# A change to a kernel

A Trainium2 kernel in raw Bass. Each change is traced through the code before it is run; then its result is given, and at the end why.

## The inputs

From the reference program:

~~~python
kernel_name = 'mk_vit_tower_postln_d1_tok_img1024_r4_8a078d'
~~~

The reference program's inputs, by name, type and shape:

~~~text
x: float32 [16, 3, 96, 96]
L0_tok_W: float32 [768, 256]
L0_attn_ln1_g: float32 [256]
L0_attn_ln1_b: float32 [256]
L0_attn_Wqkv: float32 [256, 768]
L0_attn_bqkv: float32 [768]
L0_attn_Wo: float32 [256, 256]
L0_attn_bo: float32 [256]
L0_attn_ln2_g: float32 [256]
L0_attn_ln2_b: float32 [256]
L0_attn_W1: float32 [256, 1024]
L0_attn_b1: float32 [1024]
L0_attn_W2: float32 [1024, 256]
L0_attn_b2: float32 [256]
L0_ffn_W1: float32 [8, 256, 1024]
L0_ffn_b1: float32 [8, 1024]
L0_ffn_W2: float32 [8, 1024, 256]
L0_ffn_b2: float32 [8, 256]
L0_ffn_Wr: float32 [256, 8]
L0_ffn_br: float32 [8]
~~~

## The kernel

This version passes the check below. Parts that the changes do not touch are left out, as marked.

~~~python
from contextlib import ExitStack
import numpy as np
import concourse.bass as bass
from concourse.bass import ds
from concourse import mybir
ALU = mybir.AluOpType
ACT = mybir.ActivationFunctionType
F32 = mybir.dt.float32
BF16 = mybir.dt.bfloat16
FP16 = mybir.dt.float16
I32 = mybir.dt.int32
AX = mybir.AxisListType.X
P = 128
IMGS, SEQ, D, H, HD = 16, 36, 256, 16, 16
TOK = IMGS * SEQ
KT = D // P
TILES = [(t, min(P, TOK - t)) for t in range(0, TOK, P)]
NT = len(TILES)
PATCH_K = 3 * 16 * 16 // P
F = 1024
FT = F // P
E = 8
PAIRS = IMGS // 2
EARLY_IMGS = 2 * P // SEQ // 2 * 2
HG = 2
HP = H // HG
PW = 2 * SEQ
VW = HG * HD
PARTS = ((0, 2 * P), (2 * P, TOK))
LATE = NT - 2
SL = 32
HALF = 64
PER = 2
LW = 96
CAP = PER * SL
KEPT = 2
GP = P // SL
FG = F // GP
FIXED = E * PER
SPARE = max(k + (TOK - k * CAP - k) // SL for k in range(1, E + 1) if TOK >= k * (CAP + 1))
RF = FIXED // GP
RD = -(-SPARE // GP)
NR = RF + RD
FIRST = 0
ASKED = [r for r in range(1, RF)] + [FIRST] + [r for r in range(RF, NR)]
BW = F + D
FAR = 4096.0
EXP_W = KT * F + FT * D
ROW_W = D + 2
EPS = 1e-5
ROUND = 2.0 ** 23
NEG = -1e30
def const_layout():
    at, out = 0, {}
    for name, w in (("ident", P), ("headmask", 4), ("cos", NT * HD), ("sin", NT * HD), ("before", P), ("ones", P),
                    ("vmask", D), ("causal", 8 * SEQ), ("id64", 64), ("tokno", NT),
                    ("earlier", (E + 1) * E), ("spareno", GP * RD * E), ("slotno", P), ("eidx", E), ("home", E),
                    ("away", E), ("owner", FIXED), ("part", 1)):
        out[name] = (at, at + w)
        at += w
    return out, at
def shape_constants():
# ... lines 63 to 65 left out
    def put(name, a):
        lo, hi = lay[name]
        c[:, lo:hi] = np.broadcast_to(a, (P,) + a.shape[1:]).reshape(P, hi - lo)
    put("ident", np.eye(P))
    put("headmask", ((p[:, None] % 64) // HD == np.arange(4)[None, :]).astype(np.float32))
    inv = 1.0 / 10000.0 ** (np.arange(0, HD, 2, dtype=np.float32) / np.float32(HD))
# ... lines 72 to 82 left out
    put("causal", np.tile(ca, (1, 8)))
# ... lines 84 to 96 left out
def tower(nc, xT_d, tokw_d, wqkv_d, wo_d, w1_d, w2_d, we_d, wr_d, rows_d, cols_d, eb_d, const_d, out_d):
    ctx = ExitStack()
    with ctx:
        def sb(name, shape, dt=F32):
            return ctx.enter_context(nc.sbuf_tensor(name, shape, dt))
        def sem(name):
            return ctx.enter_context(nc.semaphore(name))
        lay, cw = const_layout()
        const = sb("const", [P, cw])
        def cst(name):
            return const[:, lay[name][0]:lay[name][1]]
        ident = cst("ident")
        tok_dram = nc.dram_tensor("token_rows", [TOK + 1, ROW_W], F32, kind="Internal").ap()
        v_dram = nc.dram_tensor("v_scratch", [TOK, D], F32, kind="Internal").ap()
        RES = 2
# ... lines 112 to 114 left out
        def carve(n):
            at[0] += n
            assert at[0] <= (E - RES) * EXP_W
            return early[:, at[0] - n:at[0]]
# ... lines 119 to 139 left out
        pay = sb("pay", [P, NT, ROW_W])
        x2 = carve(NT * D).rearrange("p (i c) -> p i c", i=NT)
        nT = sb("nT", [P, KT, TOK])
        oT = nT
# ... lines 144 to 146 left out
        scr = sb("scr", [P, 6336 + 576 + 16])
        nrm = [x2, pay, pay]
        qk = scr[:, 0:1024].rearrange("p (b n) -> p b n", b=2)
        ropec = scr[:, 1024:2048].rearrange("p (b n) -> p b n", b=2)
# ... lines 151 to 153 left out
        QTW = TOK + 32
# ... lines 155 to 162 left out
        AW = NT * P // 2
# ... lines 164 to 198 left out
        score = [ctx.enter_context(nc.psum_tensor(f"bank{b}{b + 1}", [P, 1024], F32)) for b in (0, 2)]
        bank = [score[b // 2][:, (b % 2) * 512:(b % 2 + 1) * 512] for b in range(4)]
        bank45 = ctx.enter_context(nc.psum_tensor("bank45", [P, 1024], F32))
        bank += [bank45[:, 0:512], bank45[:, 512:1024]]
        bank67 = ctx.enter_context(nc.psum_tensor("bank67", [P, 1024], F32))
# ... lines 204 to 236 left out
        pT_mm = sem("pT_mm")
        pT_ready = sem("pT_ready")
        av_mm = sem("av_mm")
        oT_ready = sem("oT_ready")
        mid_ready = sem("mid_ready")
        wo_mm = sem("wo_mm")
# ... lines 243 to 286 left out
            def square_times(out):
                if y.shape[1] == 1:
                    link(eng.scalar_tensor_tensor(out=out, in0=y, scalar=y, in1=vh, op0=ALU.mult, op1=ALU.mult))
                else:
                    link(eng.tensor_tensor(a, y, y, ALU.mult))
                    link(eng.tensor_tensor(out, a, vh, ALU.mult))
# ... lines 293 to 300 left out
        def rounds_in_use(eng):
            eng.wait_ge(meta_ready, 2)
            return eng.value_load(metai[0:1, GP * RD:GP * RD + 1], min_val=RF, max_val=NR)
        def w1_of(e, g, k):
            at = e * EXP_W + (g * KT + k) * FG
            return we[:, at:at + FG]
        def w2_of(e, j):
            at = e * EXP_W + KT * F + j * D
            return we[:, at:at + D]
        flat = "p k n -> p (k n)"
        def spare_w2_of(i, j):
            at = spare_w2_at(i) + j * D
            return we[:, at:at + D]
# ... lines 314 to 316 left out
        def spare_w1_of(i, g, k):
            at = (g * KT + k) * FG
            for home in spare_homes[i]:
                if at < home.shape[-1]:
                    return home[:, at:at + FG]
                at -= home.shape[-1]
        def spare_w2_at(i):
            return i * EXP_W + (KT * F if i < 2 * GP - 2 else 0)
        def told_bank(q):
            return 4 if q == 1 else 5 if q < RF else 7
        def place(r, s):
            return s // PER + GP // PER * r if r < RF else (r - RF) % 2 * GP + s
        @block.sync
        def _(sp):
            for k in range(PATCH_K):
                sp.dma_start(xT[:, k, :], xT_d[:, k, :]).then_inc(xt_in[k], 16)
                sp.dma_start(tokw[:, k, :], tokw_d[:, k, :]).then_inc(xt_in[k], 16)
            sp.dma_start(const[:, :], const_d).then_inc(const_in, 16)
            sp.dma_start(cols[:, :], cols_d).then_inc(const_in, 16)
            sp.dma_start(rows[:, :], rows_d.broadcast_to((P, 5 * D + NT * E))).then_inc(rows_in, 16)
            sp.dma_start(wqkv[:, :, :], wqkv_d).then_inc(wqkv_in, 16)
            sp.dma_start(wo[:, :, :], wo_d).then_inc(mlp_in, 16)
            sp.dma_start(w1[:, :, :], w1_d).then_inc(mlp_in, 16)
            sp.dma_start(w2[:, :, :], w2_d).then_inc(mlp_in, 16)
            sp.dma_start(wr[:, :, 0:E], wr_d).then_inc(mlp_in, 16)
            sp.wait_ge(blank_ready, 1)
            sp.dma_start(tok_dram[0:1, :], blank[:, :]).then_inc(rows_out, 16)
            for i, (t0, n) in enumerate(TILES):
                sp.wait_ge(vt_ready, i + 1)
                sp.dma_start(v_dram[t0:t0 + n, :], vt[0:n, i, :]).then_inc(vt_out[i], 16)
                if i in (2, NT - 1):
                    part = 0 if i == 2 else 1
                    lo, hi = (0, EARLY_IMGS) if part == 0 else (EARLY_IMGS, IMGS)
                    for t in range(2) if part == 0 else range(2, NT):
                        sp.wait_ge(vt_out[t], 16)
                    for j in range(HG):
                        sp.dma_start(vrep[SEQ * j:SEQ * (j + 1), lo:hi, :],
                                     v_dram.rearrange("(i k) c -> k i c", k=SEQ)[:, lo:hi, :])\
                            .then_inc(vrep_in[part], 16)
            sp.wait_ge(bias_clear, 1)
            for q in (0, 2, 3):
                sp.dma_start(bias[q * SL:q * SL + E, :], eb_d).then_inc(bias_in, 16)
            sp.wait_ge(av_mm, PAIRS)
            for e in range(E - 1):
                sp.dma_start(we[:, e * EXP_W:(e + 1) * EXP_W], we_d[e]).then_inc(we_in[e], 16)
            sp.wait_ge(up_mm, 2 * FT)
            sp.wait_ge(hx_ready, NT)
            for e in range(E - 1, E):
                sp.dma_start(we[:, e * EXP_W:(e + 1) * EXP_W], we_d[e]).then_inc(we_in[e], 16)
            whole = TOK // P
            sp.wait_ge(pay_ready, 2)
            sp.dma_start(tok_dram[1:1 + whole * P, :].rearrange("(i p) c -> p i c", p=P), pay[:, 0:whole, :])\
                .then_inc(rows_out, 16)
            sp.dma_start(tok_dram[1 + whole * P:, :], pay[0:TOK - whole * P, whole, :]).then_inc(rows_out, 16)
            def owner(k):
                return sp.value_load(metai[0:1, k:k + 1], min_val=0, max_val=E - 1)
            def spare_up(k, e):
                i, lo = k % (2 * GP), 0
                for dst in spare_homes[i]:
                    n = dst.shape[-1]
                    sp.dma_start(dst, we_d[ds(e, 1), :, lo:lo + n].rearrange("o p c -> (o p) c"))\
                        .then_inc(spare_w1[i], 16)
                    lo += n
            def spare_down(k, e):
                at = spare_w2_at(k % (2 * GP))
                sp.dma_start(we[:, at:at + FT * D], we_d[ds(e, 1), :, KT * F:EXP_W].rearrange("o p c -> (o p) c"))\
                    .then_inc(spare_w2[k % (2 * GP)], 16)
            sp.wait_ge(meta_ready, 1)
            o = [owner(k) for k in range(4)]
            for k in range(KEPT):
                sp.wait_ge(spare_w1[k], 16 * len(spare_homes[k]))
            sp.wait_ge(up_slot[PER - 1], 1)
            spare_up(2, o[2])
            sp.wait_ge(up_slot[GP - 1], 1)
            spare_up(3, o[3])
            o += [owner(k) for k in (4, 5)]
            sp.wait_ge(up_slot[PER - 1], 2)
            spare_up(4, o[4])
            sp.wait_ge(up_slot[GP - 1], 2)
            spare_up(5, o[5])
            o += [owner(k) for k in (6, 7)]
            sp.wait_ge(round_mm, 1)
            spare_down(0, o[0])
            spare_down(1, o[1])
            sp.wait_ge(up_slot[PER - 1], 3)
            spare_up(6, o[6])
            sp.wait_ge(up_slot[GP - 1], 3)
            spare_up(7, o[7])
            sp.wait_ge(round_mm, 2)
            spare_down(2, o[2])
            spare_down(3, o[3])
            sp.wait_ge(up_slot[PER - 1], 4)
            spare_down(6, o[6])
            sp.wait_ge(up_slot[GP - 1], 4)
            spare_down(7, o[7])
            sp.wait_ge(round_mm, 3)
            spare_down(4, o[4])
            spare_down(5, o[5])
            n_rounds = rounds_in_use(sp)
            for r in range(RF + 2, NR):
                with sp.If(n_rounds > r):
                    for k in range(GP * (r - RF), GP * (r - RF + 1)):
                        e = owner(k)
                        if k % GP == 0:
                            sp.wait_ge(up_slot[GP - 1], r - 1)
                        spare_up(k, e)
                        if k % GP == 0:
                            sp.wait_ge(round_mm, r - 1)
                        spare_down(k, e)
        @block.tensor
        def _(pe):
            def transpose_tile(l, i):
                t0, n = TILES[i]
                b = bank[(1 if l == 2 else 5) + i % 2]
                pe.wait_ge(nrm_ready[l], i + 1)
                if i >= 2:
                    pe.wait_ge(nT_ready[l], i - 1)
                for k in range(KT):
                    last = pe.transpose(b[:, k * P:k * P + n], nrm[l][0:n, i, k * P:(k + 1) * P], ident[0:n, 0:n])
                last.then_inc(nT_mm[l], 1)
            def embed(i, k):
                t0, n = TILES[i]
                at = 0 if i < NT - 1 else HALF * (k % 2)
                step = 1 if i < NT - 1 else 2
                last = pe.matmul(bank[i][at:at + n, 0:D], xT[:, k, t0:t0 + n], tokw[:, k, :],
                                 start=(k < step), stop=(k >= PATCH_K - step))
                if k == PATCH_K - 1:
                    last.then_inc(tok_mm, 1)
            assert PATCH_K // 3 == 2
            for k in range(PATCH_K // 3):
                pe.wait_ge(xt_in[k], 32)
                for i in range(NT - 1):
                    embed(i, k)
            for k in range(PATCH_K // 3):
                embed(NT - 1, k)
            for i in range(NT):
                if i == NT - 1:
                    pe.wait_ge(const_in, 32)
                    transpose_tile(0, 0)
                for k in range(PATCH_K // 3, PATCH_K):
                    if i == 0:
                        pe.wait_ge(xt_in[k], 32)
                    embed(i, k)
            def project_qk(i):
                t0, n = TILES[i]
                pe.wait_ge(nT_ready[0], i + 1)
                if i == 0:
                    pe.wait_ge(wqkv_in, 16)
                if i < 2:
                    pe.wait_ge(res_ready, 2 * i + 2)
                if i >= 2:
                    pe.wait_ge(qk_ready, i - 1)
                    pe.wait_ge(vt_ready, i - 1)
                for k in range(KT):
                    last = pe.matmul(bank[2 * (i % 2)][0:n, :], nT[:, k, t0:t0 + n], wqkv[:, k, 0:2 * D],
                                     start=(k == 0), stop=(k == KT - 1))
                last.then_inc(qk_mm, 1)
            def project_v(i):
                t0, n = TILES[i]
                dst = bank[6 if i == NT - 1 else 2 * (i % 2) + 1]
                for k in range(KT):
                    last = pe.matmul(dst[0:n, 0:D], nT[:, k, t0:t0 + n], wqkv[:, k, 2 * D:3 * D],
                                     start=(k == 0), stop=(k == KT - 1))
                last.then_inc(v_mm, 1)
            def turn_qk(i):
                t0, n = TILES[i]
                pe.wait_ge(rope_ready, i + 1)
                if i == 0:
                    pe.wait_ge(res_ready, NT)
                else:
                    pe.wait_ge(qT_ready, i)
                    pe.wait_ge(km_ready, i)
                for j, dst in enumerate((bank[4][:, 0:P], bank[4][:, P:2 * P], bank[7][:, 0:P], bank[4][:, 2 * P:3 * P])):
                    last = pe.transpose(dst[:, 0:n], ropec[0:n, i % 2, j * P:(j + 1) * P], ident[0:n, 0:n])
                last.then_inc(qkT_mm, 1)
            transpose_tile(0, 1)
            for i in range(NT):
                project_qk(i)
                if i < NT - 1:
                    project_v(i)
                if i + 2 < NT:
                    transpose_tile(0, i + 2)
                if i >= 2:
                    turn_qk(i - 2)
            def scores(p):
                tiles = -(-min((2 * p + 1) * SEQ + 64, TOK) // P)
                pe.wait_ge(qT_ready, tiles)
                pe.wait_ge(km_ready, tiles)
                if p == 0:
                    pe.wait_ge(mask_ready, 2)
                    pe.wait_ge(qk_ready, NT)
                    pe.wait_ge(vt_ready, NT - 1)
                if p == PAIRS - 1:
                    pe.wait_ge(qpad_ready, 1)
                if p >= 2:
                    pe.wait_ge(dif_ready, p - 1)
                for half in range(2):
                    r = slice(64 * half, 64 * half + 64)
                    for im in range(2):
                        pe.matmul(bank[2 * (p % 2) + half][64 * im:64 * im + 64, 0:8 * SEQ], id64[r, :], caus[r, :],
                                  start=True, stop=False, skip_group_check=True)
                for t in range(KT):
                    for half in range(2):
                        r = slice(64 * half, 64 * half + 64)
                        for im in range(2):
                            q0 = (2 * p + im) * SEQ
                            last = pe.matmul(bank[2 * (p % 2) + half][64 * im:64 * im + 64,
                                                                      t * 4 * SEQ:(t + 1) * 4 * SEQ],
                                             qT[r, t, q0:q0 + 64], km[r, t, :, q0:q0 + SEQ],
                                             start=False, stop=True, skip_group_check=True)
                last.then_inc(score_mm, 1)
            def turn_probs(p):
                pe.wait_ge(prob_ready, p + 1)
                if p >= 1:
                    pe.wait_ge(pT_ready, p)
                else:
                    pe.wait_ge(nT_ready[0], NT)
                    pe.wait_ge(qT_ready, NT)
                    pe.wait_ge(km_ready, NT)
                for g in range(HP):
                    last = pe.transpose(bank45[0:HG * SEQ, g * P:(g + 1) * P],
                                        prob[:, p % 2, g * HG * SEQ:(g + 1) * HG * SEQ], ident)
                last.then_inc(pT_mm, 1)
            def values(p):
                b = bank[6 + p % 2]
                pe.wait_ge(pT_ready, p + 1)
                pe.wait_ge(vb_ready, p + 1)
                if p == 0:
                    pe.wait_ge(vt_ready, NT)
                if p >= 2:
                    pe.wait_ge(oT_ready, p - 1)
                same = cst("vmask")[0:HG * SEQ, 0:VW]
                for t in range(KT):
                    for im in range(2):
                        for g in range(4):
                            pe.matmul(b[g * VW:(g + 1) * VW, t * PW + im * SEQ:t * PW + (im + 1) * SEQ],
                                      vb[0:HG * SEQ, 2 * p + im, 4 * t + g, :],
                                      pT[0:HG * SEQ, p % 2, 4 * t + g, im * SEQ:(im + 1) * SEQ],
                                      start=True, stop=True)
                    for g in range(4):
                        last = pe.matmul(b[g * VW:(g + 1) * VW, (KT + t) * PW:(KT + t + 1) * PW], same,
                                         pT[0:HG * SEQ, p % 2, 4 * t + g, :], start=True, stop=True)
                last.then_inc(av_mm, 1)
            def out_proj(i):
                t0, n = TILES[i]
                if i == 0:
                    pe.wait_ge(mlp_in, 64)
                    pe.wait_ge(dif_ready, PAIRS)
                if i == 3:
                    pe.wait_ge(pT_ready, PAIRS)
                pe.wait_ge(oT_ready, -(-(t0 + n) // (2 * SEQ)))
                for k in range(KT):
                    last = pe.matmul(bank[i][0:n, 0:D], oT[:, k, t0:t0 + n], wo[:, k, :],
                                     start=(k == 0), stop=(k == KT - 1))
                last.then_inc(wo_mm, 1)
            project_v(NT - 1)
            turn_qk(NT - 2)
            scores(0)
            scores(1)
            turn_qk(NT - 1)
            scores(2)
            turn_probs(0)
            for p in range(2, PAIRS):
                if p >= 3:
                    scores(p)
                turn_probs(p - 1)
                values(p - 2)
            values(PAIRS - 2)
            turn_probs(PAIRS - 1)
            out_proj(0)
            values(PAIRS - 1)
            for i in range(1, NT):
                out_proj(i)
            pe.wait_ge(oT_ready, PAIRS)
            transpose_tile(1, 0)
            transpose_tile(1, 1)
            for s, (h0, h1) in enumerate(PARTS):
                pe.wait_ge(nT_ready[1], -(-h1 // P))
                for j in range(FT):
                    q = s * FT + j
                    if q < 4:
                        pe.wait_ge(x2_ready, q + 1)
                    if FT - 1 - LATE <= q < FT - 1:
                        transpose_tile(1, NT - FT + 1 + q)
                    if q >= 4:
                        pe.wait_ge(hid_ready, q - 3)
                    for k in range(KT):
                        last = pe.matmul(bank[q % 4][:, 0:h1 - h0], w1[:, k, j * P:(j + 1) * P],
                                         nT[:, k, h0:h1], start=(k == 0), stop=(k == KT - 1))
                    last.then_inc(up_mm, 1)
            for i, (t0, n) in enumerate(TILES):
                pe.wait_ge(hid_ready, FT if t0 + n <= PARTS[0][1] else 2 * FT)
                if i == 0:
                    pe.wait_ge(x2_ready, NT)
                if i == 1:
                    pe.wait_ge(nT_ready[1], NT)
                if i == NT - 1:
                    pe.wait_ge(rows_in, 16)
                    pe.wait_ge(wide_ready, 1)
                    pe.matmul(bank[3][:, 0:NT * LW].rearrange("p (i e) -> p i e", e=LW)[:, :, 0:E], cst("ones")[0:1, :],
                              rows[0:1, 5 * D:].rearrange("p (i e) -> p i e", e=E),
                              start=True, stop=False, skip_group_check=True)
                for j in range(FT):
                    at = 0 if i < NT - 1 else HALF * (j % 2)
                    step = 1 if i < NT - 1 else 2
                    last = pe.matmul(bank[(4 + i) % 8][at:at + n, 0:D], hidT[:, j, t0:t0 + n], w2[:, j, :],
                                     start=(j < step), stop=(j >= FT - step))
                last.then_inc(down_mm, 1)
            def logits(i):
                t0, n = TILES[i]
                pe.wait_ge(nT_ready[2], i + 1)
                for k in range(KT):
                    last = pe.matmul(bank[3][0:n, i * LW:(i + 1) * LW], nT[:, k, t0:t0 + n], wr[:, k, :],
                                     start=False, stop=(k == KT - 1), skip_group_check=True)
                return last
            def keep_busy(n):
                for _ in range(n):
                    pe.matmul(bank[7][:, 0:2 * P], ident, const[:, 0:2 * P], start=True, stop=True)
            transpose_tile(2, 0)
            for i in range(1, NT):
                if i == NT - 1:
                    logits(i - 1)
                    keep_busy(1)
                transpose_tile(2, i)
                if i < NT - 1:
                    logits(i - 1)
            last = logits(NT - 1)
            last.then_inc(logit_mm, 1)
            def up_bias(r, lo=0, hi=GP):
                for s in range(lo, hi):
                    if r:
                        pe.wait_ge(eh_ready[s], r)
                    for g in range(GP):
                        pe.matmul(bank[s][g * SL:(g + 1) * SL, 0:FG], mine[:, r * P + s * SL:r * P + (s + 1) * SL],
                                  biasb[:, g * FG:(g + 1) * FG], start=True, stop=False)
            pe.wait_ge(mine_ready, 1)
            pe.wait_ge(bias_split, 3)
            up_bias(0, 0, GP - 1)
            keep_busy(1)
            pe.wait_ge(onehot_ready, 1)
            pe.wait_ge(bf_ready, 3)
            pe.matmul(bank[4][:, 0:(NT + 1) * E], beforeb[:, :], onehotb[:, :, :].rearrange("p i e -> p (i e)"),
                      start=True, stop=False, skip_group_check=True)
            for j in range(NT):
                later = NT - j
                last = pe.matmul(bank[4][:, (j + 1) * E:(NT + 1) * E].rearrange("p (i e) -> p i e", e=E), onesb[:, :],
                                 onehotb[:, j:j + 1, :].broadcast_to((P, later, E)),
                                 start=False, stop=(j == NT - 1), skip_group_check=True)
            last.then_inc(rank_mm, 1)
            keep_busy(3)
            def number(q):
                pe.wait_ge(permb_ready, q + 1)
                dst = bank[told_bank(q)][:, 2 * P + q:2 * P + q + 1]
                for i, (t0, n) in enumerate(TILES):
                    last = pe.matmul(dst, permb[q % len(permb)][0:n, i, :], tokb[0:n, i:i + 1],
                                     start=(i == 0), stop=(i == NT - 1))
                last.then_inc(tid_mm, 1)
            def gather():
                for k in range(KT):
                    for i, (t0, n) in enumerate(TILES):
                        if k == 0 and i in (0, 2):
                            pe.wait_ge(perm_ready, 1 if i == 0 else 2)
                        last = pe.matmul(bank[6 + k][:, 0:P], pay[0:n, i, k * P:(k + 1) * P],
                                         perm[0:n, i, :], start=(i == 0), stop=(i == NT - 1))
                    last.then_inc(gather_mm, 1)
                    if k == 0:
                        number(0)
                number(1)
            def turn(r):
                pe.wait_ge(xr_in[r], 16)
                if r > 1:
                    pe.wait_ge(turn_ready, r - 1)
                for k in range(KT):
                    last = pe.transpose(bank[6][:, k * P:(k + 1) * P], xr[:, r, k * P:(k + 1) * P], ident)
                last.then_inc(turn_mm, 1)
            def up(r):
                for s in range(GP):
                    e = place(r, s)
                    if r < RF:
                        pe.wait_ge(we_in[e], 16)
                    else:
                        pe.wait_ge(spare_w1[e], 16 * len(spare_homes[e]) * ((r - RF) // 2 + 1))
                    for k in range(KT):
                        for g in range(GP):
                            last = pe.matmul(bank[s][g * SL:(g + 1) * SL, 0:FG],
                                             xeT[:, r % 2, k, s * SL:(s + 1) * SL],
                                             w1_of(e, g, k) if r < RF else spare_w1_of(e, g, k),
                                             start=False, stop=(k == KT - 1))
                    last.then_inc(up_slot[s], 1)
            def down(r):
                y = bank[4 + r % 2]
                if r >= 2:
                    pe.wait_ge(y_read, r - 1)
                for s in range(GP):
                    pe.matmul(y[s * SL:(s + 1) * SL, 0:D], mine[:, r * P + s * SL:r * P + (s + 1) * SL],
                              biasb[:, F:BW], start=True, stop=False)
                for j in range(FT):
                    for s in range(GP):
                        if j == 0:
                            if r >= RF:
                                pe.wait_ge(spare_w2[place(r, s)], 16 * ((r - RF) // 2 + 1))
                            pe.wait_ge(ehT_ready[s], r + 1)
                        last = pe.matmul(y[s * SL:(s + 1) * SL, 0:D], ehT[:, r % 2, s, j * SL:(j + 1) * SL],
                                         w2_of(place(r, s), j) if r < RF else spare_w2_of(place(r, s), j),
                                         start=False, stop=(j == FT - 1))
                last.then_inc(round_mm, 1)
            pe.wait_ge(shift_ready, 1)
            gather()
# ... lines 725 to 765 left out
        def _(v):
            count = [0]
            def link(ins):
                count[0] += 1
                ins.then_inc(dve, 1)
                v.wait_ge(dve, count[0])
            def mark(ins):
                count[0] += 1
                ins.then_inc(dve, 1)
            seen = [0]
            def stats(src, i):
                n = TILES[i][1]
                seen[0] += 1
                link(v.bn_stats(bst[0:n, i, :], src[0:n, i, :]))
                v.bn_aggr(mv[0:n, i, :], bst[0:n, i, :]).then_inc(stat_ready, 1)
            def normalise(l, src, lo, hi):
                v.wait_ge(stat_ready, seen[0])
                vh, y, a, b = (nw[:, j, lo:hi] for j in range(4))
                inverse_root(v, link, vh, y, a, b, mv[:, lo:hi, 1])
                for i in range(lo, hi):
                    n = TILES[i][1]
                    v.tensor_scalar(nrm[l][0:n, i, 0:D], src[0:n, i, :], mv[0:n, i, 0:1], nw[0:n, 1, i:i + 1],
                                    ALU.subtract, ALU.mult).then_inc(nrm_ready[l], 1)
            def empty_qk(i):
                n = TILES[i][1]
                v.wait_ge(qk_mm, i + 1)
                if i == 0:
                    v.wait_ge(rows_in, 16)
                if i >= 2:
                    v.wait_ge(ropec_ready, i - 1)
                v.tensor_tensor(qk[0:n, i % 2, :], bank[2 * (i % 2)][0:n, :], rows[0:n, 0:2 * D],
                                ALU.add).then_inc(qk_ready, 1)
            def empty_v(i):
                n = TILES[i][1]
                src = bank[6 if i == NT - 1 else 2 * (i % 2) + 1]
                v.wait_ge(v_mm, i + 1)
                v.tensor_tensor(vt[0:n, i, :], src[0:n, 0:D], rows[0:n, 2 * D:3 * D],
                                ALU.add).then_inc(vt_ready, 1)
            def rotate(i):
                n = TILES[i][1]
                v.wait_ge(qk_ready, i + 1)
                if i >= 2:
                    v.wait_ge(rope_ready, i - 1)
                q4 = qk[0:n, i % 2, :].rearrange("p (h a c) -> p h a c", a=2, c=HD // 2)
                s4 = ropes[0:n, i % 2, :].rearrange("p (h a c) -> p h a c", a=2, c=HD // 2)
                sn = cst("sin")[0:n, i * HD:(i + 1) * HD].rearrange("p (o a c) -> p o a c", o=1, a=2)
                for a in range(2):
                    last = v.tensor_tensor(s4[:, :, a, :], q4[:, :, 1 - a, :],
                                           sn[:, :, a, :].broadcast_to((n, 2 * H, HD // 2)), ALU.mult)
                last.then_inc(ropes_ready, 1)
            def mask_keys(i):
                t0, n = TILES[i]
                v.wait_ge(qkT_mm, i + 1)
                src = bank[7][:, 0:n].rearrange("p (o n) -> p o n", o=1).broadcast_to((P, 4, n))
                hm = cst("headmask").rearrange("p (h o) -> p h o", o=1).broadcast_to((P, 4, n))
                v.tensor_tensor(km[:, 0, :, t0:t0 + n], src, hm, ALU.mult).then_inc(km_ready, 1)
            link(v.memset(mv[:, :, :], 1.0))
            link(v.memset(onehotb[:, :, :], 0.0))
            for lo, hi in ((0, 1), (1, 3), (3, NT)):
                for i in range(lo, hi):
                    if i == NT - 1:
                        n = TILES[i][1]
                        v.wait_ge(half_ready, 1)
                        v.tensor_tensor(res[0:n, i, :], bank[i][0:n, 0:D], res[0:n, i, :], ALU.add).then_inc(res_ready, 1)
                    v.wait_ge(res_ready, i + 1)
                    stats(res, i)
                normalise(0, res, lo, hi)
            v.wait_ge(const_in, 32)
            for i in range(NT):
                empty_qk(i)
                if i < NT - 1:
                    empty_v(i)
                rotate(i)
                if i >= 2:
                    mask_keys(i - 2)
            empty_v(NT - 1)
            mask_keys(NT - 2)
            def soft_in(p):
                v.wait_ge(score_mm, p + 1)
                if p >= 2:
                    v.wait_ge(prob_ready, p - 1)
                s4 = score[p % 2][:, :].rearrange("p (b n) -> p b n", b=2)[:, :, 0:8 * SEQ]\
                    .rearrange("p b (h k) -> p b h k", k=SEQ)
                link(v.tensor_reduce(mx[:, p % 2, :].rearrange("p (b h) -> p b h", b=2), s4, AX, ALU.max))
                v.tensor_tensor(dif[:, p % 2, :].rearrange("p (b h k) -> p b h k", b=2, k=SEQ), s4,
                                mx[:, p % 2, :].rearrange("p (b h o) -> p b h o", b=2, o=1)
                                .broadcast_to((P, 2, 8, SEQ)), ALU.subtract).then_inc(dif_ready, 1)
            def soft_out(p):
                v.wait_ge(av_mm, p + 1)
                b = bank[6 + p % 2]
                link(v.reciprocal(rinv[:, p % 2, :], b[:, KT * PW:2 * KT * PW]))
                v.tensor_tensor(oT[:, :, p * PW:(p + 1) * PW], b[:, 0:KT * PW].rearrange("p (t n) -> p t n", t=KT),
                                rinv[:, p % 2, :].rearrange("p (t n) -> p t n", t=KT), ALU.mult).then_inc(oT_ready, 1)
            def add_x2(i):
                n = TILES[i][1]
                v.wait_ge(wo_mm, i + 1)
                v.wait_ge(mid_ready, i + 1)
                v.tensor_tensor(x2[0:n, i, :], bank[i][0:n, 0:D], mid[0:n, i, :], ALU.add).then_inc(x2_ready, 1)
                v.wait_ge(x2_ready, i + 1)
                stats(x2, i)
            soft_in(0)
            mask_keys(NT - 1)
            for p in range(1, PAIRS + 2):
                if p < PAIRS:
                    soft_in(p)
                if p == PAIRS + 1:
                    add_x2(0)
                if p >= 2:
                    soft_out(p - 2)
            add_x2(1)
            normalise(1, x2, 0, 2)
            for i in range(2, NT):
                add_x2(i)
            normalise(1, x2, 2, NT)
            v.wait_ge(bias_in, 16 * 3)
            link(v.tensor_copy(biasb[:, :], bias[:, :]))
            for lo in (2 * SL, 3 * SL):
                link(v.tensor_tensor(bias[lo:, :], bias[lo:, :], biasb[lo:, :], ALU.subtract))
                link(v.tensor_copy(biasb[lo:, :], bias[lo:, :]))
            v.sem_inc(bias_split, 3)
            for lo, hi in ((0, 2), *((i, i + 1) for i in range(2, NT))):
                for i in range(lo, hi):
                    n = TILES[i][1]
                    v.wait_ge(down_mm, i + 1)
                    v.wait_ge(hx_ready, i + 1)
                    link(v.tensor_tensor(mid[0:n, i, :], bank[(4 + i) % 8][0:n, 0:D], res[0:n, i, :], ALU.add))
                    if i == NT - 1:
                        link(v.tensor_tensor(mid[0:n, i, :], bank[(4 + i) % 8][HALF:HALF + n, 0:D], mid[0:n, i, :], ALU.add))
                    stats(mid, i)
                normalise(2, mid, lo, hi)
            lgb = [P, NT, E]
            v.tensor_copy(pay[:, :, D + 1], cst("tokno")).then_inc(pay_ready, 1)
            v.wait_ge(logit_mm, 1)
            full = NT - 1
            last_n = TILES[full][1]
            lgp = bank[3][:, 0:NT * LW].rearrange("p (i e) -> p i e", e=LW)[:, :, 0:E]
            link(v.tensor_reduce(lmax[:, :], lgp, AX, ALU.max))
            top = lmax[:, :].rearrange("p (i o) -> p i o", o=1).broadcast_to(lgb)
            link(v.tensor_tensor(first[:, :, :], lgp, top, ALU.is_equal))
            v.tensor_tensor(lg[:, :, :], lgp, top, ALU.subtract).then_inc(shift_ready, 1)
            eidx = cst("eidx").rearrange("p (o e) -> p o e", o=1).broadcast_to(lgb)
            link(v.scalar_tensor_tensor(out=first[:, :, :], in0=first[:, :, :], scalar=-float(E), in1=eidx,
                                        op0=ALU.mult, op1=ALU.add))
            link(v.tensor_reduce(row[:, :], first[:, :, :], AX, ALU.min))
            chosen = row[:, :].rearrange("p (i o) -> p i o", o=1).broadcast_to(lgb)
            v.tensor_tensor(onehotb[:, 0:full, :], first[:, 0:full, :], chosen[:, 0:full, :], ALU.is_equal)
            v.tensor_tensor(onehotb[0:last_n, full, :], first[0:last_n, full, :], chosen[0:last_n, full, :],
                            ALU.is_equal).then_inc(onehot_ready, 1)
            link(v.tensor_tensor(onehot[:, :, :], first[:, :, :], chosen, ALU.is_equal))
            v.wait_ge(expl_ready, 1)
            link(v.tensor_reduce(gate[:, :], lg[:, :, :], AX, ALU.add))
            v.reciprocal(pay[:, :, D], gate[:, :]).then_inc(pay_ready, 1)
            link(v.tensor_scalar(seat[:, :], row[:, :], float(CAP), float(CAP * E), ALU.mult, ALU.add))
            v.wait_ge(rank_mm, 1)
            ranks = bank[4][:, 0:NT * E].rearrange("p (i e) -> p i e", e=E)
            mark(v.tensor_scalar(cnt[:, 0, :], bank[4][:, NT * E:(NT + 1) * E], (SL - 1) / 2 - CAP, 1.0 / SL, ALU.add, ALU.mult))
            link(v.tensor_tensor(first[:, :, :], ranks, onehot[:, :, :], ALU.mult))
            mark(v.tensor_scalar(cnt[:, 1, :], cnt[:, 0, :], 0.0, ROUND, ALU.max, ALU.add))
            link(v.tensor_reduce(row[:, :], first[:, :, :], AX, ALU.add))
            t9 = tmp[:, 0:(E + 1) * E].rearrange("p (a b) -> p a b", b=E)
            mark(v.scalar_tensor_tensor(out=t9, in0=cnt[:, 1, :].rearrange("p (o e) -> p o e", o=1).broadcast_to((P, E + 1, E)),
                                        scalar=-ROUND, in1=cst("earlier").rearrange("p (a b) -> p a b", b=E),
                                        op0=ALU.add, op1=ALU.mult))
            mark(v.tensor_scalar(over[:, :], row[:, :], float(CAP), FAR, ALU.is_ge, ALU.mult))
            link(v.tensor_tensor(seat[:, :], row[:, :], seat[:, :], ALU.add))
            mark(v.tensor_reduce(runs[:, :], t9, AX, ALU.add))
            link(v.tensor_tensor(row[:, :], seat[:, :], over[:, :], ALU.add))
            def place_rows(lo, hi):
                v.tensor_tensor(perm[:, lo:hi, :],
                                row[:, lo:hi].rearrange("p (i o) -> p i o", o=1).broadcast_to((P, hi - lo, P)),
                                cst("slotno").rearrange("p (o n) -> p o n", o=1).broadcast_to((P, hi - lo, P)),
                                ALU.is_equal).then_inc(perm_ready, 1)
            def ask(q, where):
                if q >= len(permb):
                    v.wait_ge(tid_mm, q - len(permb) + 1)
                v.scalar_tensor_tensor(out=permb[q % len(permb)],
                                       in0=where[:, :].rearrange("p (i o) -> p i o", o=1).broadcast_to((P, NT, P)),
                                       scalar=float(-P * ASKED[q]),
                                       in1=cst("slotno").rearrange("p (o n) -> p o n", o=1).broadcast_to((P, NT, P)),
                                       op0=ALU.add, op1=ALU.is_equal).then_inc(permb_ready, 1)
            def told(lo, hi):
                v.wait_ge(tid_mm, hi)
                v.tensor_copy(tidi[:, lo:hi], bank[told_bank(lo)][:, 2 * P + lo:2 * P + hi]).then_inc(tid_ready, 1)
            tc = tmp[:, :].rearrange("p (c e) -> p c e", e=E)
            mark(v.tensor_tensor(tc, begins.rearrange("p (o e) -> p o e", o=1).broadcast_to((P, GP * RD, E)),
                                 cst("spareno").rearrange("p (c e) -> p c e", e=E), ALU.is_le))
            place_rows(0, 2)
            v.wait_ge(dve, count[0])
            mark(v.tensor_reduce(meta[:, :], tc, AX, ALU.add))
            place_rows(2, NT)
            v.wait_ge(dve, count[0])
            v.tensor_copy(metai[:, 0:GP * RD], meta[:, :]).then_inc(meta_ready, 1)
            mark(v.tensor_scalar(more[:, 0:1], runs[:, E:], (GP - 1) / 2, 1.0 / GP, ALU.add, ALU.mult))
            ask(0, row)
            v.wait_ge(dve, count[0])
            mark(v.tensor_scalar(more[:, 0:1], more[:, 0:1], RF + ROUND, None, ALU.add))
            ask(1, row)
            v.wait_ge(dve, count[0])
            v.tensor_scalar(metai[:, GP * RD:GP * RD + 1], more[:, 0:1], -ROUND, None, ALU.add).then_inc(meta_ready, 1)
            told(0, 1)
            told(1, 2)
# ... lines 967 to 983 left out
            def turn_hidden(r):
                for s in range(GP):
                    v.wait_ge(eh_ready[s], r + 1)
                    if r >= 2:
                        v.wait_ge(round_mm, r - 1)
                    v.transpose(ehT[:, r % 2, s, :], eh[:, s, :]).then_inc(ehT_ready[s], 1)
            closed = [0]
            def close(ins):
                closed[0] += 1
                ins.then_inc(fin, 1)
                v.wait_ge(fin, closed[0])
# ... lines 995 to 1031 left out
        def _(a):
            def keep_tokens(i):
                n = TILES[i][1]
                a.wait_ge(tok_mm, i + 1)
                if i < NT - 1:
                    a.activation(res[0:n, i, :], bank[i][0:n, 0:D], ACT.Copy).then_inc(res_ready, 1)
                else:
                    a.activation(res[0:n, i, :], bank[i][HALF:HALF + n, 0:D], ACT.Copy).then_inc(half_ready, 1)
            def affine_T(l, i, g, b):
                t0, n = TILES[i]
                a.wait_ge(nT_mm[l], i + 1)
                for k in range(KT):
                    last = a.activation(nT[:, k, t0:t0 + n], bank[5 + i % 2][:, k * P:k * P + n], ACT.Identity,
                                        scale=cols[:, g * KT + k:g * KT + k + 1],
                                        bias=cols[:, b * KT + k:b * KT + k + 1])
                last.then_inc(nT_ready[l], 1)
            def copy_qT(i):
                t0, n = TILES[i]
                a.wait_ge(qkT_mm, i + 1)
                for h in range(4):
                    a.activation(km[:, 1, h, t0:t0 + n], bank[4][:, 2 * P:2 * P + n], ACT.Copy,
                                 scale=cst("headmask")[:, h:h + 1])
                a.activation(qT[:, :, t0:t0 + n], bank[4][:, 0:2 * P].rearrange("p (t n) -> p t n", t=KT)[:, :, 0:n],
                             ACT.Copy).then_inc(qT_ready, 1)
# ... lines 1056 to 1068 left out
            def exps(p):
                a.wait_ge(dif_ready, p + 1)
                if p >= 2:
                    a.wait_ge(pT_mm, p - 1)
                a.activation(prob[:, p % 2, :], dif[:, p % 2, :], ACT.Exp, scale=float(HD) ** -0.5)\
                    .then_inc(prob_ready, 1)
            def copy_pT(p):
                a.wait_ge(pT_mm, p + 1)
                if p >= 2:
                    a.wait_ge(av_mm, p - 1)
                a.activation(pT[0:HG * SEQ, p % 2, :, :].rearrange("p g (i n) -> p (g i) n", i=2),
                             bank45[0:HG * SEQ, :].rearrange("p (g n) -> p g n", n=64)[:, :, 0:SEQ],
                             ACT.Copy).then_inc(pT_ready, 1)
            for p in range(PAIRS + 1):
                if p >= 2:
                    copy_pT(p - 1)
                if p < PAIRS:
                    exps(p)
                if p == 1:
# ... lines 1088 to 1106 left out
            def hidden(r):
                for s in range(GP):
                    a.wait_ge(up_slot[s], r + 1)
                    if r:
                        a.wait_ge(ehT_ready[s], r)
                    a.activation(eh[:, s, :], bank[s][:, 0:FG], ACT.Gelu).then_inc(eh_ready[s], 1)
            def keep_turned(r):
                a.wait_ge(turn_mm, r)
                a.activation(xeT[:, r % 2, :, :].rearrange("p k n -> p (k n)"), bank[6][:, 0:KT * P], ACT.Copy)\
                    .then_inc(turn_ready, 1)
            def keep_spare_up(k, e):
                lo = 0
                for dst in spare_homes[k]:
                    n = dst.shape[-1]
                    a.activation(dst, we[:, ds(e * EXP_W + lo, n)], ACT.Copy).then_inc(spare_w1[k], 16)
                    lo += n
            def keep_gathered(k):
                a.wait_ge(gather_mm, k + 1)
                a.activation(xeT[:, 0, k, :], bank[6 + k][:, 0:P], ACT.Copy).then_inc(gather_ready, 1)
# ... lines 1126 to 1128 left out
            def owner(k):
                return a.value_load(metai[0:1, k:k + 1], min_val=0, max_val=E - 1)
# ... lines 1131 to 1144 left out
        def _(g):
# ... lines 1146 to 1148 left out
            g.tensor_copy(beforeb[:, :], cst("before")).then_inc(bf_ready, 1)
# ... lines 1150 to 1155 left out
            def link(ins):
                count[0] += 1
                ins.then_inc(pl, 1)
                g.wait_ge(pl, count[0])
# ... lines 1160 to 1171 left out
            R = HG * SEQ
            vm = cst("vmask")[0:R, :].rearrange("p (i c) -> p i c", i=1).broadcast_to((R, 2, D))
            for p in range(PAIRS):
                if p == 0:
                    g.wait_ge(vrep_in[0], 16 * HG)
# ... lines 1177 to 1191 left out
            for i, (t0, n) in enumerate(TILES):
                link(g.tensor_tensor(res[0:n, i, :], res[0:n, i, :], x2[0:n, i, :], ALU.add))
                g.tensor_tensor(res[0:n, i, :], res[0:n, i, :], rows[0:n, 4 * D:5 * D], ALU.add).then_inc(hx_ready, 1)
            def fetch(q, told):
                r = ASKED[q]
                g.wait_ge(tid_ready, told)
                g.indirect_dma_start(xr[:, r, :], None, tok_dram, bass.IndirectOffsetOnAxis(tidi[:, q:q + 1], 0))\
                    .then_inc(xr_in[r], 16)
# ... lines 1200 to 1208 left out
            def store(r):
                o = r % 3
                g.wait_ge(eout_ready, 2 * r + 2)
                g.indirect_dma_start(out_d, bass.IndirectOffsetOnAxis(eti[:, o:o + 1], 0), eout[o], None,
                                     bounds_check=TOK - 1, oob_is_err=False).then_inc(out_st[o], 16)
# ... lines 1214 to 1221 left out
def kernel(x, L0_tok_W, L0_attn_ln1_g, L0_attn_ln1_b, L0_attn_Wqkv, L0_attn_bqkv, L0_attn_Wo, L0_attn_bo,
# ... lines 1223 to 1226 left out
    def on_partitions(w):
        w = np.asarray(w)
        return w.reshape(-1, P, w.shape[-1]).transpose(1, 0, 2)
# ... lines 1230 to 1236 left out
    rows = np.concatenate([np.asarray(L0_attn_bqkv)[qkv_cols], np.asarray(L0_attn_bo), np.asarray(L0_attn_b2),
                           np.tile(np.asarray(L0_ffn_br), NT)])[None, :]
# ... lines 1239 to 1251 left out
    args = [nc.dram_tensor(k + "_in", a.shape, F32, kind="ExternalInput").ap() for k, a in arrays.items()]
    out = nc.dram_tensor("out", (TOK, D), F32, kind="ExternalOutput").ap()
# ... lines 1254 to 1257 left out
~~~

## The check

Each version is built for the chip and then run in the instruction-level simulator with its race detector on. The run must end, and the outputs must be finite and agree with the reference within bounds. A version can fail by a data race, a semaphore race, a deadlock, NaN or inf, wrong values, a read of memory that it has not written, or a refusal by the build. The simulator fills memory that was never written with NaN and refuses most reads of bytes that still belong to an earlier tile. The race detector takes semaphore waits and drains, with what follows from them, as order. Queue order serves between TensorE's matmuls and transposes, except in the row-tile case below; on another engine it does not order a compute instruction's write after an earlier compute instruction's read, whatever the distance. It also counts as data races, when nothing orders them, two engines on one PSUM bank and 32-partition quadrant, reads included; two matmuls from different row tiles of one tiling mode into one bank and quadrant; and two Pool instructions in which different Q7 cores both read or both write the same 16 partitions, the cores being counted from each operand's start partition. A wait on an engine's compute instruction covers its earlier compute instructions. Most reads of SBUF or PSUM bytes last written under another tensor's name are refused, padding included.

## Change 1, to the kernel above

~~~diff
--- before.py
+++ after.py
@@ -425,6 +425,9 @@
                         spare_down(k, e)
         @block.tensor
         def _(pe):
+            def keep_busy(n, b=7):
+                for _ in range(n):
+                    pe.matmul(bank[b][:, 0:2 * P], ident, const[:, 0:2 * P], start=True, stop=True)
             def transpose_tile(l, i):
                 t0, n = TILES[i]
                 b = bank[(1 if l == 2 else 5) + i % 2]
@@ -584,16 +587,22 @@
             values(PAIRS - 2)
             turn_probs(PAIRS - 1)
             out_proj(0)
+            out_proj(1)
             values(PAIRS - 1)
-            for i in range(1, NT):
-                out_proj(i)
-            pe.wait_ge(oT_ready, PAIRS)
+            out_proj(2)
+            pe.wait_ge(oT_ready, PAIRS - 1)
+            pe.wait_ge(pT_ready, PAIRS)
+            keep_busy(3, 5)
             transpose_tile(1, 0)
             transpose_tile(1, 1)
+            keep_busy(1, 7)
             for s, (h0, h1) in enumerate(PARTS):
                 pe.wait_ge(nT_ready[1], -(-h1 // P))
                 for j in range(FT):
                     q = s * FT + j
+                    if q == 1:
+                        out_proj(NT - 2)
+                        out_proj(NT - 1)
                     if q < 4:
                         pe.wait_ge(x2_ready, q + 1)
                     if FT - 1 - LATE <= q < FT - 1:
@@ -629,9 +638,6 @@
                     last = pe.matmul(bank[3][0:n, i * LW:(i + 1) * LW], nT[:, k, t0:t0 + n], wr[:, k, :],
                                      start=False, stop=(k == KT - 1), skip_group_check=True)
                 return last
-            def keep_busy(n):
-                for _ in range(n):
-                    pe.matmul(bank[7][:, 0:2 * P], ident, const[:, 0:2 * P], start=True, stop=True)
             transpose_tile(2, 0)
             for i in range(1, NT):
                 if i == NT - 1:
@@ -870,10 +876,10 @@
                     soft_in(p)
                 if p == PAIRS + 1:
                     add_x2(0)
+                    add_x2(1)
+                    normalise(1, x2, 0, 2)
                 if p >= 2:
                     soft_out(p - 2)
-            add_x2(1)
-            normalise(1, x2, 0, 2)
             for i in range(2, NT):
                 add_x2(i)
             normalise(1, x2, 2, NT)
~~~

### Trace

1. The diff, in order.
   - Hunk 1 moves `keep_busy` to the head of the tensor block and adds a bank argument `b=7`.
   - Hunk 2 reorders the PE queue. `out_proj(1)` goes ahead of `values(7)` and `out_proj(2)` follows it. The wait `oT_ready` 8 becomes `oT_ready` 7 plus `pT_ready` 8. `keep_busy(3, 5)` is put on bank 5 before the transposes and `keep_busy(1, 7)` on bank 7 after them. `out_proj(3)` and `out_proj(4)` move into the up loop at q = 1.
   - Hunk 3 drops the old `keep_busy` definition.
   - Hunk 4 moves `add_x2(1)` and `normalise(1, x2, 0, 2)` on the vector queue to p = 9, ahead of `soft_out(7)`.

2. Constants. TOK = 576, NT = 5, PAIRS = 8, PW = 72, KT = 2, FT = 8, VW = 32. Tiles start at 0, 128, 256, 384 and 512, the last with 64 rows. `transpose_tile(1, i)` uses `bank[5 + i % 2]`, and `values(p)` uses `bank[6 + p % 2]`.

3. Hunks 1 and 3. The later calls `keep_busy(1)` and `keep_busy(3)` take b = 7, as the old body did. The operands `ident` and `const[:, 0:2 * P]` are SBUF fp32 and the output is 256 fp32 columns, half a bank. `const` is loaded by a DMA counted in `const_in`, which PE awaited at 32 during the embedding. Nothing is wrong in the definition itself.

4. Does moving `out_proj(1)` before `values(7)` deadlock? It waits `oT_ready` for ceil(256/72) = 4, that is `soft_out(3)`. On the vector queue, `soft_out(0)` to `soft_out(6)` run at p = 2 to 8, before p = 9. At p = 9 `add_x2(0)` needs `wo_mm` 1 and `add_x2(1)` needs `wo_mm` 2. PE supplies both after `values(6)` and `turn_probs(7)`, neither of which needs anything from p = 9. `values(7)` waits `oT_ready` 6, which `soft_out(5)` gives. `soft_out(7)` then needs `av_mm` 8 from `values(7)`. There is no cycle here.

5. Do the late `out_proj(3)` and `out_proj(4)` deadlock? At q = 0 PE waits `nT_ready[1]` 2 and `x2_ready` 1; those come from the scalar copies after the transposes and from `add_x2(0)`. At q = 1 `out_proj(3)` waits `oT_ready` ceil(512/72) = 8, which `soft_out(7)` gives independently of PE's later work. At q = 2 and q = 3 `x2_ready` 3 and 4 need `wo_mm` 3 and 4, already issued. The scalar lines between attention and the up phase are left out, but their printed helpers `affine_T` and `copy_pT` wait only on PE counts reached by then. No cycle is visible.

6. `oT` is `nT`: can `affine_T(1, i)` overwrite columns that an `out_proj` still reads? `affine_T(1, 0)` and `(1, 1)` write columns 0 to 255 after `nT_mm[1]` 1 and 2. The PE transposes behind those counts come after `out_proj(0)`, `(1)` and `(2)`, and the Trainium skill's TensorE page says matmuls start and complete in program order. `out_proj(3)` and `(4)` read columns 384 to 575. Transposes of tiles 2, 3 and 4 fall at q = 4, 5, 6 (4 <= q < 7, tile q - 2), after q = 1. `soft_out(7)` writes columns 504 to 575, disjoint from 0 to 255, and the up matmuls of part 0 read only 0 to 255. That aliasing holds.

7. Bank 5 under `keep_busy(3, 5)`. Its last reader is `copy_pT(7)`, which reads `bank45` and raises `pT_ready` to 8. The new `pe.wait_ge(pT_ready, PAIRS)` stands directly before, so the write is ordered. `transpose_tile(1, 0)` then overwrites bank 5 in PE order.

8. Bank 6 under `transpose_tile(1, 1)`. Its last reader is `soft_out(6)`, whose final `tensor_tensor` raises `oT_ready` to 7. The new `pe.wait_ge(oT_ready, PAIRS - 1)` covers it, and the linked reciprocal precedes it. Ordered.

9. Banks 3 and 4 under the moved projections. `out_proj(3)` writes bank 3, last read by `soft_in(7)`; `dif_ready` 8 was awaited in `out_proj(0)`. `out_proj(4)` writes bank 4, covered by `pT_ready` 8. The up write to bank 3 at q = 3 waits `x2_ready` 4, so `add_x2(3)` has read it. These close.

10. Bank 7 under `keep_busy(1, 7)`. `values(7)` writes `bank[7]`, all four 32-row groups, columns 0 to 287: values in 0 to 143, sums in 144 to 287. Its reader is `soft_out(7)`: `v.reciprocal(rinv[:, p % 2, :], b[:, KT * PW:2 * KT * PW])` and then the multiply from `b[:, 0:KT * PW]`, which raises `oT_ready` to 8. `keep_busy(1, 7)` writes columns 0 to 255 of the same bank with start=True. Which PE wait orders it after `oT_ready` 8?
    - Waits before it are `oT_ready` 6 (`out_proj(2)`), `oT_ready` 7, `pT_ready` 8, and `nrm_ready[1]` 1 and 2 in the two transposes. For i = 0 and 1 there is no `nT_ready` wait.
    - `nrm_ready[1]` 1 and 2 come from `normalise(1, x2, 0, 2)`, which hunk 4 now places before `soft_out(7)` on the vector queue. It therefore proves nothing about that read. In the old order, normalisation followed `soft_out(7)`, and PE also awaited 8.
    - The first `oT_ready` 8 wait is in `out_proj(3)` at q = 1, after `keep_busy(1, 7)`.

    So no order exists between the PE write and the vector reads of bank 7, over all four quadrants. The timing also coincides: the last normalise instruction releases the transposes and the dummy matmul just as the vector queue enters `soft_out(7)`. The PSUM page of the Trainium skill names a TensorE write with a VectorE read of one bank and quadrant as a collision, and the values may be replaced by `const` data.

11. Hunk 4's own accesses. `seen[0]` is 7 at this `normalise`, matching five earlier `stats` plus two, and `nrm[1]` is `pay`. `x2` rows 0 and 1 are written after `wo_mm` and `mid_ready`; the carve's neighbours are in left-out lines, but row 0 was already written at this place. Nothing further is found.

12. Weighing. The one fault is the unordered bank 7 access, present on every schedule since no semaphore joins the two sides. Wrong values could follow, but the race detector meets it first. The forecast is a data race between `keep_busy(1, 7)` and `soft_out(7)`.

Verdict before the run: it fails with a data race (chance of passing: 3 in 100).

### Result

The version failed with a data race.

~~~text
PsumBankConflict: PSUM bank conflict (core 0): PE WRITE(bank67) and the earlier DVE READ(bank67) both use PSUM bank 7, partitions 0-31, and nothing orders them: the earlier instruction is DVE instruction #116 and engine PE is only synchronized with DVE instructions through #115.
Prior Instruction I-2365 : DVE Reciprocal wait:S[av_mm]>=8 out=[dt.float32@rinv_set+144:[[288, 128], [1, 144]]] in=[dt.float32@bank67_set+656:[[1024, 128], [1, 144]]]  update:S[dve]++1
Current Instruction I-1015 :  PE Matmult out=[dt.float32@bank67_set+512:[[1024, 128], [1, 256]]] in=[dt.float32@const_set:[[1530, 128], [1, 256]], dt.float32@const_set:[[1530, 128], [1, 128]]] start_tensor_calc=True stop_tensor_calc=True tile_size=(128, 128) tile_position=(0, 0) 
~~~

## Trying a fix

Step 10 found it: the message's bank 7 `Reciprocal`, DVE #116, is that of `soft_out(7)`, waiting `av_mm` 8; the `Matmult` is `keep_busy(1, 7)`, and PE is synchronised only through #115. The dummy needs a bank already released; bank 3 is, by `dif_ready` 8.

~~~diff
--- before.py
+++ after.py
@@ -596,5 +596,5 @@
             transpose_tile(1, 0)
             transpose_tile(1, 1)
-            keep_busy(1, 7)
+            keep_busy(1, 3)
             for s, (h0, h1) in enumerate(PARTS):
                 pe.wait_ge(nT_ready[1], -(-h1 // P))
~~~

Bank 3 was last read by `soft_in(7)`, and `out_proj(0)` already waited `dif_ready` 8. Its next writer is `out_proj(3)`, later in PE order with start=True, and `add_x2(3)` waits `wo_mm` 4. `add_x2(2)` may still read bank 2, a different bank of the same tensor. Bank 7 is next written after `oT_ready` 8. No count or space changes. A hidden fault in left-out lines is the remaining, small risk. Chance of passing: 93 in 100.

The patched version passed the check.

The run confirms that with the dummy matmul on bank 3 no race, deadlock or wrong value remains in the simulator; the patched version was not run on a chip. The patch cures the fault and adds no wait, so `soft_out(7)` may still overlap the dummy matmul. It gives up no part of the change. Bank 4 would also do, after the `pT_ready` 8 wait. No run tested a hunk alone.

## Why change 1 failed

The rule that decides the case is in the PSUM page of the Trainium skill: PE and DVE may not use one bank and quadrant unordered. Before change 1, PE waited for `oT_ready` `PAIRS` before its transposes and had no dummy matmul there.

That page measured an error and wrong data on trn2 for overlapping accesses, so on a chip the kernel's run would end with that error, and its result could be wrong, when the two overlap. Without such an overlap the result is wrong too if the dummy matmul lands after `values(7)` and before the reads of `soft_out(7)`, since it overwrites columns 0 to 255 of bank 7, which they read.

The trace in hindsight. The forecast was right, and step 10 decided it.

Step 5 left the scalar lines between attention and the up phase open, and step 11 left the carve's neighbours open. The patched version keeps the same reordering and passes the check, which settles both doubts for the simulator. The closings on bank 5, bank 6 and the late `out_proj` calls in steps 5 to 9 likewise stand there. Step 10's remark that values may be replaced by `const` data was not put to a run of its own.

To carry over. When a consumer engine's work is reordered so that an earlier count releases the producer, recheck which reads that count still covers, and check every added matmul's PSUM bank and quadrants against the reads and writes of other engines there, before it and after it.
